# A change to a kernel

A Trainium2 kernel in raw Bass. Each change is traced through the code before it is run; then its result is given, and at the end why.

## The inputs

The reference program's inputs, by name, type and shape:

~~~text
x: float32 [1250, 512]
src: int32 [21250]
dst: int32 [21250]
edge_attr_64: float32 [21250, 64]
edge_type_32: int32 [21250]
edge_weight1: float32 [21250, 1]
L0_gnn_bases: float32 [8, 512, 512]
L0_gnn_w_comp: float32 [32, 8]
L0_gnn_h_bias: float32 [512]
L1_gnn_W1: float32 [1088, 512]
L1_gnn_b1: float32 [512]
L1_gnn_W2: float32 [512, 512]
L1_gnn_b2: float32 [512]
L1_gnn_W3: float32 [1024, 512]
L1_gnn_b3: float32 [512]
L1_gnn_W4: float32 [512, 512]
L1_gnn_b4: float32 [512]
L1_gnn_gamma: float32 [512]
L1_gnn_beta: float32 [512]
~~~

## The kernel

This version passes the check below. Parts that the changes do not touch are left out, as marked.

~~~python
from contextlib import ExitStack
import concourse.bass as bass
from concourse import mybir
F32 = mybir.dt.float32
F32R = mybir.dt.float32r
I32 = mybir.dt.int32
ALU = mybir.AluOpType
ACT = mybir.ActivationFunctionType
AX_X = mybir.AxisListType.X
P = 128
N = 1250
E = 21250
D = 512
KC = D // P
ED = 64
R = 32
NB = 8
NP = 125
NT = N // NP
TG = 4
GROUPS = -(-E // (P * TG * 2)) * 2
T = GROUPS * TG
EPAD = T * P
FULL = E // P
REST = E - FULL * P
# ... lines 26 to 31 stand in the diff
CHUNKS = T // TCH
U_MAX = 1e18
EPS = 1e-5
def wait(eng, sem, value):
    if not (isinstance(value, int) and value <= 0):
# ... lines 37 to 55 stand in the diff
        def psum(stack, name, shape):
            return stack.enter_context(nc.psum_tensor(name, shape, F32))
        def sem(stack, name):
            return stack.enter_context(nc.semaphore(name))
        src_idx = sbuf(whole, "src_idx", [P, T], I32)
        dst_idx = sbuf(whole, "dst_idx", [P, T], I32)
# ... lines 62 to 67 stand in the diff
        layer0 = whole.enter_context(ExitStack())
        coef = sbuf(layer0, "coef", [P, T + TG, NB])
        with ExitStack() as st:
            norm_sb = sbuf(st, "norm_sb", [P, T])
            wc = sbuf(st, "wc", [R, NB])
            etype_b = sbuf(st, "etype_b", [R, 2, TCH * P], I32)
# ... lines 74 to 79 stand in the diff
            far = sbuf(st, "far", [P, 2])
            far1 = sbuf(st, "far1", [P, 1])
# ... lines 82 to 88 left out
            base_ps = psum(st, "base_ps", [P, 512])
# ... lines 90 to 94 left out
            made = sem(st, "made")
            pads = sem(st, "pads")
            consts = sem(st, "consts")
            base_done = sem(st, "base_done")
# ... lines 99 to 102 left out
            hot = sem(st, "hot")
# ... lines 104 to 110 left out
            with nc.Block() as block:
                @block.sync
                def _(eng):
                    eng.dma_start(dst_idx[:, :], dst_t).then_inc(idx_in, 16)
                    eng.dma_start(x1[:, :, :], x_v).then_inc(x_in, 16)
                    eng.dma_start(src_idx[:, :], src_t).then_inc(idx_in, 16)
                    eng.dma_start(norm_sb[:, :], norm_t).then_inc(idx_in, 16)
                    eng.dma_start(wc[:, :], w_comp).then_inc(idx_in, 16)
                    for c in range(CHUNKS):
                        wait(eng, hot, c - 1)
# ... lines 121 to 127 left out
                def _(eng):
                    eng.memset(ident[:, :], 0.0).then_inc(made, 1)
                    eng.wait_ge(made, 1)
                    eng.affine_select(out=ident[:, :], in_=ident[:, :], compare_op=ALU.not_equal,
                                      fill=1.0, base=0, pattern=[[-1, P]], channel_multiplier=1)\
                        .then_inc(made, 1)
# ... lines 134 to 139 stand in the diff
                    eng.memset(dst_rel[:, T:T + TG], -1.0).then_inc(consts, 1)
                    eng.memset(coef[:, T:T + TG, :], 0.0).then_inc(consts, 1)
                    eng.memset(far[:, :], 0.0).then_inc(consts, 1)
                    eng.memset(eps[:, :], EPS).then_inc(consts, 1)
                    eng.wait_ge(idx_in, 64)
                    eng.tensor_scalar(dst_row[:, :], dst_idx[:, :], 0.0, None, ALU.max)\
# ... lines 146 to 153 stand in the diff
                    for t in range(NT):
                        eng.wait_ge(stat, t + 1)
                        eng.bn_aggr(mv[:, t, :], stats[:, t, :]).then_inc(stat, 1)
# ... lines 157 to 162 stand in the diff
                    eng.wait_ge(check, 2)
                    eng.tensor_tensor(off[:, :], off[:, :], off[:, :], ALU.mult).then_inc(check, 1)
                    eng.wait_ge(check, 3)
                    eng.wait_ge(consts, 5)
                    eng.reduce_max(far[:, 0:1], off[:, 0:FULL], axis=AX_X).then_inc(check, 1)
                    if REST:
                        eng.reduce_max(far[0:REST, 1:2], off[0:REST, FULL:FULL + 1], axis=AX_X)\
                            .then_inc(check, 1)
                    eng.wait_ge(check, 4 + (REST > 0))
                    eng.reduce_max(far1[:, :], far[:, :], axis=AX_X).then_inc(check, 1)
                    eng.wait_ge(far_t, 1)
                    eng.reduce_max(wide_f[:, 0:1], far_ps[0:1, 0:P], axis=AX_X).then_inc(flag_at, 1)
# ... lines 175 to 180 left out
                    for t in range(NT):
                        eng.tensor_scalar(h0[:, t, :], x1[:, t, :], mv[:, t, 0:1], rstd[:, t:t + 1],
                                          ALU.subtract, ALU.mult).then_inc(norm_at, 1)
# ... lines 184 to 202 left out
                def _(eng):
# ... lines 204 to 210 left out
                    for c in range(CHUNKS):
                        eng.wait_ge(hot, c + 1)
                        wait(eng, coef_at, c - 1)
# ... lines 214 to 224 left out
        with ExitStack() as st:
            G = sbuf(st, "G", [P, KC, NB, NPAD])
            with ExitStack() as st2:
                scatter_layer0(nc, st2, sbuf, psum, sem, G, h0_rows, src_idx, dst_idx, dst_row,
                               dst_rel, coef, iota, wide)
            with ExitStack() as st2:
                apply_bases(nc, st2, sbuf, psum, sem, G, bases, h_bias, x1)
        layer0.close()
        with ExitStack() as st:
# ... lines 234 to 249 stand in the diff
    idx = sbuf(st, "l0_idx", [P, ROWS], I32)
    S = sbuf(st, "S", [P, ROWS, NB, WN])
    ps = psum(st, "l0_ps", [P, BANKS, KC * NB * WN])
# ... lines 253 to 264 left out
    def gather(eng, i, q, rows_free, per_tile, carry):
        if q % TG == 0:
            half = slice(q, q + TG)
            for k in range(q, q + TG):
                wait(eng, rows_in[k], 16 * i)
            eng.tensor_copy(idx[:, half], src_idx[:, bass.ds(ROWS * i + q, TG)]).then_inc(idx_at, 1)
# ... lines 271 to 276 left out
    def gathers(eng, rows_free, per_tile):
        carry = carrier(eng, pool_turns)
# ... lines 279 to 298 left out
    with nc.Block() as block:
        @block.gpsimd
        def _(eng):
            general = eng.value_load(wide[0:1, 0:1], min_val=0, max_val=1)
# ... lines 303 to 307 left out
        def _(eng):
            general = eng.value_load(wide[0:1, 0:1], min_val=0, max_val=1)
# ... lines 310 to 318 left out
            with eng.Else():
                eng.sem_inc(w_mm, ROWS * WINDOWS)
                carry = carrier(eng, pe_turns)
# ... lines 322 to 331 left out
        def _(eng):
            general = eng.value_load(wide[0:1, 0:1], min_val=0, max_val=1)
# ... lines 334 to 368 left out
def apply_bases(nc, st, sbuf, psum, sem, G, bases, h_bias, x1):
# ... lines 370 to 372 left out
    bias = sbuf(st, "bias0", [NP, D])
    ps = psum(st, "b_ps", [P, 8, D])
# ... lines 375 to 381 left out
    with nc.Block() as block:
# ... lines 383 to 393 left out
        def _(eng):
            for m in range(2 * pieces):
# ... lines 396 to 398 left out
                for k in range(ROUND):
# ... lines 400 to 402 left out
                    mm = eng.matmul(ps[0:NP, t % 8, :], G[:, c, b, t * NP:(t + 1) * NP],
# ... lines 404 to 407 left out
        def _(eng):
            eng.wait_ge(bias_in, 16)
            for t in range(NT):
                eng.wait_ge(used, pieces * (t // ROUND + 1))
                eng.tensor_tensor(x1[:, t, :], x1[:, t, :], ps[0:NP, t % 8, :], ALU.add)\
# ... lines 413 to 419 stand in the diff
    mv = sbuf(st, "mv1", [NP, NT, 2])
# ... lines 421 to 427 stand in the diff
    eps_at = sem(st, "eps1_at")
    stat = sem(st, "stat1")
    std_at = sem(st, "std1_at")
    norm_at = sem(st, "norm1_at")
    h_at = sem(st, "h1_at")
    tp_done = sem(st, "tp1_done")
# ... lines 434 to 439 stand in the diff
        def _(eng):
            for a in range(2):
                eng.dma_start(w1ab[:, a, :, :],
# ... lines 443 to 452 stand in the diff
        def _(eng):
            eng.memset(eps[:, :], EPS).then_inc(eps_at, 1)
            for t in range(NT):
                eng.bn_stats(stats[:, t, :], x1[:, t, :]).then_inc(stat, 1)
# ... lines 457 to 462 left out
            for t in range(NT):
                eng.tensor_scalar(h1[:, t, :], x1[:, t, :], mv[:, t, 0:1], rstd[:, t:t + 1],
                                  ALU.subtract, ALU.mult).then_inc(norm_at, 1)
# ... lines 466 to 480 stand in the diff
                .then_inc(std_at, 1)
            for t in range(NT):
                eng.wait_ge(tp_done, t + 1)
# ... lines 484 to 489 stand in the diff
                eng.wait_ge(h_at, t + 1)
                wait(eng, ht_at, t - 1)
                for c in range(KC):
                    mm = eng.transpose(tp[:, t % 2, c * P:c * P + NP], h1[:, t, c * P:(c + 1) * P],
                                       ident[0:NP, 0:NP])
                mm.then_inc(tp_done, 1)
            transposes(0)
            eng.wait_ge(w_in, 48)
            for t in range(NT):
# ... lines 499 to 501 left out
                for a in range(2):
                    if a == 0:
                        wait(eng, ab_at, 2 * (t - 1))
                    for c in range(KC):
# ... lines 506 to 516 stand in the diff
    h_hi = sbuf(st, "h_hi", [P, 2, D], F32R)
    h_lo = sbuf(st, "h_lo", [P, 2, D], F32R)
# ... lines 519 to 531 stand in the diff
    pg = psum(st, "pg", [P, 2, D])
    w_in = sem(st, "w2_in")
# ... lines 534 to 544 stand in the diff
    cut1 = sem(st, "cut1")
    ln1 = sem(st, "ln1")
    tanh1 = sem(st, "tanh1")
    hid = sem(st, "hid")
    exp2 = sem(st, "exp2")
    cut2 = sem(st, "cut2")
    ln2 = sem(st, "ln2")
    tanh2 = sem(st, "tanh2")
    msg = sem(st, "msg")
    t_mm = sem(st, "t_mm")
# ... lines 555 to 557 left out
    z2_at = sem(st, "z2_at")
    one_at = sem(st, "one_at")
    sum_mm = sem(st, "sum_mm")
# ... lines 561 to 568 left out
    def grp(i, d):
        return 2 * i + d
    def tile(i, d, k):
        return 2 * TG * i + TG * d + k
# ... lines 573 to 579 stand in the diff
        with eng.Fori(0, (hi - lo + 1) // 2, 1) as i:
            for p in range(2):
                step(i, lo + p, None)
        for j in range(hi + 1, last + 1):
            step(0, j, j)
    def there(j, d):
        return j is None or 0 <= j + d < GROUPS
    def pe_program(eng, general):
        carry = carrier(eng, pe_turns)
# ... lines 589 to 599 stand in the diff
            wait(eng, lo_at, tile(i, d, k) - 1)
            for c in range(KC):
                mm = eng.transpose(pt[:, k % 2, c * P:(c + 1) * P],
                                   U1[:, d % 2, k * D + c * P:k * D + (c + 1) * P], ident[:, :])
            mm.then_inc(t_mm, 1)
        def hidden_products(i, d, k):
            eng.wait_ge(lo_at, tile(i, d, k) + 1)
            wait(eng, z2_at, tile(i, d, k) - 1)
            n = 0
            for c in range(KC):
                for part, w in ((h_hi, w2_hi), (h_hi, w2_lo), (h_lo, w2_hi)):
                    mm = eng.matmul(pz2[:, k % 2, :], part[:, k % 2, c * P:(c + 1) * P], w[:, c, :],
                                    start=(n == 0), stop=(n == 3 * KC - 1))
                    n += 1
            mm.then_inc(z2_mm, 1)
# ... lines 615 to 619 left out
        def sum_products(i, d, k):
            if k == 0:
                eng.wait_ge(msg, grp(i, d) + 1)
            t = tile(i, d, k)
            if not general:
                eng.wait_ge(one_at, t + 1)
                eng.wait_ge(sum_at, t + 1)
                window_products(d % 2, k).then_inc(sum_mm, 1)
            else:
                carry()
                with eng.Fori(0, WINDOWS, 1) as w:
# ... lines 631 to 703 stand in the diff
        def cut(u, i, d, exp, done):
            eng.wait_ge(exp, grp(i, d) + 1)
            eng.tensor_scalar(u[:, d % 2, :], u[:, d % 2, :], U_MAX, None, ALU.min).then_inc(done, 1)
        def times(u, z, i, d, tanh, done):
            eng.wait_ge(tanh, grp(i, d) + 1)
            eng.tensor_tensor(u[:, d % 2, :], u[:, d % 2, :], z[:, d % 2, :], ALU.mult)\
                .then_inc(done, 1)
        def lo_part(i, d, k):
            eng.wait_ge(hi_at, tile(i, d, k) + 1)
            eng.tensor_tensor(h_lo[:, k % 2, :], pt[:, k % 2, :], h_hi[:, k % 2, :].bitcast(F32),
                              ALU.subtract).then_inc(lo_at, 1)
        def second_preactivation(i, d, k):
            t = tile(i, d, k)
            if k == 0:
                wait(eng, msg, grp(i, d - 1))
            eng.wait_ge(z2_mm, t + 1)
# ... lines 720 to 725 stand in the diff
                eng.tensor_scalar(one[:, d % 2, k, :], iota[:, :], dst_rel[:, bass.ds(t, 1)],
                                  None, ALU.is_equal).then_inc(one_at, 1)
        def add_window(k, base):
            window = aggt[:, :, bass.ds(base, WN)]
            return eng.tensor_tensor(window, window,
                                     pg[:, k % 2, 0:KC * WN].rearrange("p (c n) -> p c n", c=KC),
                                     ALU.add)
        def sum_up(i, d, k):
            t = tile(i, d, k)
            s = d % 2
            if not general:
                eng.wait_ge(sum_mm, t + 1)
                eng.wait_ge(sum_at, 2 + t)
                start = eng.snap(starts[k], min_val=0, max_val=N - 1)
                add_window(k, start).then_inc(sum_at, 1)
            else:
                eng.wait_ge(g_at, t * WINDOWS + 1)
                eng.tensor_copy(node[:, :], dst_idx[:, bass.ds(t, 1)]).then_inc(g_node, 1)
                with eng.Fori(0, WINDOWS, 1) as w:
                    n = t * WINDOWS + w
                    eng.wait_ge(g_node, n + t + 1)
                    eng.tensor_scalar(one[:, s, k, :], iota[:, :], node[:, :], None,
                                      ALU.is_equal).then_inc(g_one, 1)
                    eng.wait_ge(g_one, n + 1)
                    eng.tensor_scalar(node[:, :], node[:, :], -float(WN), None, ALU.add)\
                        .then_inc(g_node, 1)
                    eng.wait_ge(g_mm, n + 1)
# ... lines 753 to 794 stand in the diff
        raw2 = U2[:, 0, :].rearrange("p (c n) -> p c n", c=KC)
        rawc = U2[:, 1, 0:D]
        eng.tensor_copy(w2_hi[:, :, :], raw2).then_inc(w_split, 1)
        eng.tensor_copy(wc_hi[:, :], rawc).then_inc(w_split, 1)
# ... lines 799 to 843 stand in the diff
            program(eng, 0)
        with eng.Else():
            program(eng, 1)
    with nc.Block() as block:
        @block.sync
        def _(eng):
            eng.dma_start(U2[:, 0, :].rearrange("p (c n) -> p c n", c=KC),
                          w2.rearrange("(c p) n -> p c n", p=P)).then_inc(w_in, 16)
            eng.dma_start(b2b[:, :], b2.partition_broadcast(P)).then_inc(w_in, 16)
# ... lines 853 to 873 stand in the diff
        @block.scalar
        def _(eng):
            act_program(eng, 0)
        @block.vector
        def _(eng):
            branch(eng, dve_program)
def node_mlp(nc, st, sbuf, psum, sem, x1, h1, h1t, aggt, ident, w3, b3, w4, b4, gamma, beta, out_v):
    w3s = sbuf(st, "w3s", [P, 2 * KC, D])
    w4s = sbuf(st, "w4s", [P, KC, D])
    rows = sbuf(st, "rows5", [NP, 4, D])
# ... lines 884 to 899 left out
    cut = sem(st, "cut")
# ... lines 901 to 916 left out
    with nc.Block() as block:
# ... lines 918 to 928 left out
        def _(eng):
            eng.wait_ge(w_in, 96)
            def first(t):
                wait(eng, z_at, t - 1)
                for c in range(2 * KC):
                    lhs = (h1t if c < KC else aggt)[:, c % KC, t * NP:(t + 1) * NP]
# ... lines 935 to 977 left out
        def _(eng):
# ... lines 979 to 1011 left out
            for t in range(NT):
                eng.tensor_scalar(h1[:, t, :], h1[:, t, :], mv[:, t, 0:1], rstd[:, t:t + 1],
                                  ALU.subtract, ALU.mult).then_inc(f1, 1)
                eng.wait_ge(f1, t + 1)
                eng.tensor_tensor(h1[:, t, :], h1[:, t, :], rows[:, 2, :], ALU.mult).then_inc(f2, 1)
                eng.tensor_tensor(x1[:, t, :], x1[:, t, :], rows[:, 3, :], ALU.add).then_inc(f3, 1)
                eng.wait_ge(f2, t + 1)
                eng.wait_ge(f3, t + 1)
                eng.tensor_tensor(x1[:, t, :], x1[:, t, :], h1[:, t, :], ALU.add).then_inc(f4, 1)
def kernel(x, src, dst, edge_attr_64, edge_type_32, edge_weight1, L0_gnn_bases, L0_gnn_w_comp,
# ... lines 1022 to 1026 left out
    def padded(a, fill):
        a = np.asarray(a).reshape(E)
        return np.concatenate([a, np.full(EPAD - E, fill, a.dtype)])
    def by_tile(a, fill):
        return np.ascontiguousarray(padded(a, fill).reshape(T, P).T)
# ... lines 1032 to 1038 stand in the diff
        "b4": L1_gnn_b4, "gamma": L1_gnn_gamma, "beta": L1_gnn_beta,
    }
    nc = bacc.Bacc("TRN2", target_bir_lowering=False, num_devices=1)
    arrays, args = {}, []
    for name, a in given.items():
        a = np.ascontiguousarray(a)
        arrays[f"in_{name}"] = a
        args.append(nc.dram_tensor(f"in_{name}", a.shape, mybir.dt.from_np(a.dtype),
                                   kind="ExternalInput").ap())
    args.append(nc.dram_tensor("out_0", (N, D), F32, kind="ExternalOutput").ap())
# ... lines 1049 to 1051 left out
~~~

## The check

Each version is built for the chip and then run in the instruction-level simulator with its race detector on. The run must end, and the outputs must be finite and agree with the reference within bounds. A version can fail by a data race, a semaphore race, a deadlock, NaN or inf, wrong values, a read of memory that it has not written, or a refusal by the build. The simulator fills memory that was never written with NaN and refuses most reads of bytes that still belong to an earlier tile. The race detector takes semaphore waits and drains, with what follows from them, as order. Queue order serves between TensorE's matmuls and transposes, except in the row-tile case below; on another engine it does not order a compute instruction's write after an earlier compute instruction's read, whatever the distance. It also counts as data races, when nothing orders them, two engines on one PSUM bank and 32-partition quadrant, reads included; two matmuls from different row tiles of one tiling mode into one bank and quadrant; and two Pool instructions in which different Q7 cores both read or both write the same 16 partitions, the cores being counted from each operand's start partition. A wait on an engine's compute instruction covers its earlier compute instructions. Most reads of SBUF or PSUM bytes last written under another tensor's name are refused, padding included.

## Change 1, to the kernel above

~~~diff
--- before.py
+++ after.py
@@ -26,6 +26,7 @@
 WN = 16
 WINDOWS = -(-N // WN)
 NPAD = N + WN
+BR = ED
 ROWS = 8
 BANKS = 4
 TCH = 21
@@ -37,19 +38,17 @@
         eng.wait_ge(sem, value)
 def carrier(eng, turns):
     return lambda: eng.sem_inc(turns, 1)
-def gnn_kernel(nc, x, src_t, dst_t, etype, norm_t, edge_attr, bases, w_comp, h_bias, w1, b1, w2, b2,
+def gnn_kernel(nc, x, src_t, dst_t, dst_e, etype, norm_t, edge_attr, bases, w_comp, h_bias, w1, b1, w2, b2,
                w3, b3, w4, b4, gamma, beta, out):
     h0_rows = nc.dram_tensor("h0_rows", [N, D], F32, kind="Internal").ap()
     xa_rows = nc.dram_tensor("xa_rows", [N, D], F32, kind="Internal").ap()
-    xb_rows = nc.dram_tensor("xb_rows", [N, D], F32, kind="Internal").ap()
+    xb_parts = nc.dram_tensor("xb_parts", [NPAD, 2, D], F32, kind="Internal").ap()
     by_tile = "(t p) f -> p t f"
     x_v = x.rearrange(by_tile, p=NP)
     out_v = out.rearrange(by_tile, p=NP)
     h0_v = h0_rows.rearrange(by_tile, p=NP)
     xa_v = xa_rows.rearrange(by_tile, p=NP)
-    xb_v = xb_rows.rearrange(by_tile, p=NP)
-    def row_over_partitions(v, parts):
-        return v.rearrange("(a f) -> a f", a=1).partition_broadcast(parts) if 0 else v.partition_broadcast(parts)
+    xb_v = xb_parts[0:N, :, :].rearrange("(t p) h f -> p t h f", p=NP)
     with ExitStack() as whole:
         def sbuf(stack, name, shape, dt=F32):
             return stack.enter_context(nc.sbuf_tensor(name, shape, dt))
@@ -62,6 +61,7 @@
         dst_row = sbuf(whole, "dst_row", [P, T], I32)
         dst_rel = sbuf(whole, "dst_rel", [P, T + TG])
         wide = sbuf(whole, "wide", [1, 1], I32)
+        win_node = sbuf(whole, "win_node", [P, T])
         iota = sbuf(whole, "iota", [P, WN])
         ident = sbuf(whole, "ident", [P, P])
         x1 = sbuf(whole, "x1", [NP, NT, D])
@@ -74,6 +74,8 @@
             type_hot = sbuf(st, "type_hot", [R, 2, TCH * P])
             rel_id_i = sbuf(st, "rel_id_i", [R, 1], I32)
             rel_id = sbuf(st, "rel_id", [R, 1])
+            half_i = sbuf(st, "half_i", [P, 1], I32)
+            half_f = sbuf(st, "half_f", [P, 1])
             ones = sbuf(st, "ones", [1, P])
             base_f = sbuf(st, "base_f", [1, T])
             off = sbuf(st, "off", [P, T])
@@ -134,6 +136,7 @@
                     eng.iota(iota[:, :], [[1, WN]], base=0, channel_multiplier=0,
                              allow_small_or_imprecise_dtypes=True).then_inc(made, 1)
                     eng.iota(rel_id_i[:, :], [[0, 1]], base=0, channel_multiplier=1).then_inc(made, 1)
+                    eng.iota(half_i[:, :], [[0, 1]], base=0, channel_multiplier=1).then_inc(made, 1)
                 @block.vector
                 def _(eng):
                     eng.memset(ones[:, :], 1.0).then_inc(consts, 1)
@@ -146,8 +149,12 @@
                         .then_inc(base_done, 1)
                     eng.wait_ge(base_done, 1)
                     eng.tensor_copy(base_f[:, :], dst_row[0:1, :]).then_inc(base_done, 1)
-                    eng.wait_ge(made, 4)
+                    eng.wait_ge(made, 5)
                     eng.tensor_copy(rel_id[:, :], rel_id_i[:, :]).then_inc(base_done, 1)
+                    eng.tensor_scalar(half_i[:, :], half_i[:, :], 1, None, ALU.logical_shift_right)\
+                        .then_inc(base_done, 1)
+                    eng.wait_ge(base_done, 4)
+                    eng.tensor_copy(half_f[:, :], half_i[:, :]).then_inc(base_done, 1)
                     eng.wait_ge(x_in, 16)
                     for t in range(NT):
                         eng.bn_stats(stats[:, t, :], x1[:, t, :]).then_inc(stat, 1)
@@ -157,6 +164,10 @@
                     eng.wait_ge(base_at, 1)
                     eng.tensor_tensor(dst_rel[:, 0:T], dst_idx[:, :], base_ps[:, 0:T], ALU.subtract)\
                         .then_inc(check, 1)
+                    eng.wait_ge(base_done, 5)
+                    eng.tensor_scalar(win_node[BR:BR + 2 * WN, :], base_ps[BR:BR + 2 * WN, 0:T],
+                                      half_f[BR:BR + 2 * WN, :], -BR / 2, ALU.add, ALU.add)\
+                        .then_inc(base_done, 1)
                     eng.wait_ge(check, 1)
                     eng.tensor_scalar(off[:, :], dst_rel[:, 0:T], -(WN - 1) / 2, None, ALU.add)\
                         .then_inc(check, 1)
@@ -234,16 +245,15 @@
             h1 = sbuf(st, "h1", [NP, NT, D])
             h1t = sbuf(st, "h1t", [P, KC, N])
             with ExitStack() as st2:
-                node_products(nc, st2, sbuf, psum, sem, x1, h1, h1t, ident, w1, b1, xa_v, xb_v)
+                node_products(nc, st2, sbuf, psum, sem, x1, h1, h1t, ident, w1, b1, xa_v, xb_v,
+                              xb_parts)
             aggt = sbuf(st, "aggt", [P, KC, NPAD])
             with ExitStack() as st2:
-                edge_mlp(nc, st2, sbuf, psum, sem, aggt, xa_rows, xb_rows, edge_attr, w1, w2, b2,
-                         src_idx, dst_idx, dst_row, dst_rel, iota, ident, wide)
+                edge_mlp(nc, st2, sbuf, psum, sem, aggt, xa_rows, xb_parts, edge_attr, w1, w2, b2,
+                         src_idx, dst_idx, dst_e, dst_row, dst_rel, win_node, iota, ident, wide)
             with ExitStack() as st2:
                 node_mlp(nc, st2, sbuf, psum, sem, x1, h1, h1t, aggt, ident, w3, b3, w4, b4, gamma,
                          beta, out_v)
-def gather_ahead(eng, idx_sem, slot, table, first):
-    eng.tensor_copy(slot, table[:, bass.ds(first, TG)]).then_inc(idx_sem, 1)
 def scatter_layer0(nc, st, sbuf, psum, sem, G, h0_rows, src_idx, dst_idx, dst_row, dst_rel, coef,
                    iota, wide):
     rows = sbuf(st, "rows", [P, ROWS, D])
@@ -413,7 +423,7 @@
                     .then_inc(got, 1)
                 eng.wait_ge(got, t + 1)
                 eng.tensor_tensor(x1[:, t, :], x1[:, t, :], bias[:, :], ALU.add).then_inc(x1_at, 1)
-def node_products(nc, st, sbuf, psum, sem, x1, h1, h1t, ident, w1, b1, xa_v, xb_v):
+def node_products(nc, st, sbuf, psum, sem, x1, h1, h1t, ident, w1, b1, xa_v, xb_v, xb_parts):
     w1ab = sbuf(st, "w1ab", [P, 2, KC, D])
     b1b = sbuf(st, "b1b", [NP, D])
     stats = sbuf(st, "stats1", [NP, NT, 6])
@@ -421,7 +431,10 @@
     std = sbuf(st, "std1", [NP, NT])
     rstd = sbuf(st, "rstd1", [NP, NT])
     eps = sbuf(st, "eps1", [NP, 1])
-    rows_ab = sbuf(st, "rows_ab", [NP, 2, 2, D])
+    rows_a = sbuf(st, "rows_a", [NP, 2, D])
+    rows_b = sbuf(st, "rows_b", [NP, 2, D])
+    parts_b = sbuf(st, "parts_b", [NP, 2, 2, D], F32R)
+    pad_b = sbuf(st, "pad_b", [WN, 2, D], F32R)
     tp = psum(st, "tp1", [P, 2, D])
     ps = psum(st, "ab_ps", [P, 4, D])
     w_in = sem(st, "w1_in")
@@ -434,6 +447,9 @@
     ht_at = sem(st, "h1t_at")
     ab_mm = sem(st, "ab_mm")
     ab_at = sem(st, "ab_at")
+    parts_at = sem(st, "parts_at")
+    pad_at = sem(st, "pad_at")
+    pad_out = sem(st, "pad_out")
     ab_out = [sem(st, f"ab_out{i}") for i in range(2)]
     with nc.Block() as block:
         @block.sync
@@ -443,10 +459,15 @@
                               w1[a * D:(a + 1) * D, :].rearrange("(c p) n -> p c n", p=P))\
                     .then_inc(w_in, 16)
             eng.dma_start(b1b[:, :], b1.partition_broadcast(NP)).then_inc(w_in, 16)
-            for t in range(NT):
-                eng.wait_ge(ab_at, 2 * t + 2)
-                eng.dma_start(xa_v[:, t, :], rows_ab[:, t % 2, 0, :]).then_inc(ab_out[t % 2], 16)
-                eng.dma_start(xb_v[:, t, :], rows_ab[:, t % 2, 1, :]).then_inc(ab_out[t % 2], 16)
+            eng.wait_ge(pad_at, 2)
+            eng.dma_start(xb_parts[N:NPAD, :, :], pad_b[:, :, :].bitcast(F32)).then_inc(pad_out, 16)
+            for t in range(NT):
+                eng.wait_ge(ab_at, 2 * t + 1)
+                eng.dma_start(xa_v[:, t, :], rows_a[:, t % 2, :]).then_inc(ab_out[t % 2], 16)
+                eng.wait_ge(parts_at, 2 * t + 2)
+                eng.dma_start(xb_v[:, t, :, :], parts_b[:, t % 2, :, :].bitcast(F32))\
+                    .then_inc(ab_out[t % 2], 16)
+            eng.wait_ge(pad_out, 16)
             for s in range(2):
                 eng.wait_ge(ab_out[s], 32 * (NT // 2))
         @block.vector
@@ -466,15 +487,31 @@
                 eng.wait_ge(norm_at, 2 + t)
                 eng.tensor_scalar(h1[:, t, :], h1[:, t, :], 0.0, None, ALU.max).then_inc(h_at, 1)
             eng.wait_ge(w_in, 48)
+            eng.memset(rows_b[:, 0, :], 0.0).then_inc(pad_at, 1)
+            eng.wait_ge(pad_at, 1)
+            eng.tensor_copy(pad_b[:, :, :], rows_b[0:WN, 0, :].unsqueeze(1).to_broadcast([WN, 2, D]))\
+                .then_inc(pad_at, 1)
+            eng.wait_ge(pad_at, 2)
             for t in range(NT):
                 eng.wait_ge(ab_mm, 2 * t + 2)
                 if t >= 2:
                     eng.wait_ge(ab_out[t % 2], 32 * (t // 2))
-                eng.tensor_copy(rows_ab[:, t % 2, 0, :], ps[0:NP, 2 * (t % 2), :]).then_inc(ab_at, 1)
-                eng.tensor_tensor(rows_ab[:, t % 2, 1, :], ps[0:NP, 2 * (t % 2) + 1, :], b1b[:, :],
+                eng.tensor_copy(rows_a[:, t % 2, :], ps[0:NP, 2 * (t % 2), :]).then_inc(ab_at, 1)
+                wait(eng, parts_at, 2 * (t - 1))
+                eng.tensor_tensor(rows_b[:, t % 2, :], ps[0:NP, 2 * (t % 2) + 1, :], b1b[:, :],
                                   ALU.add).then_inc(ab_at, 1)
+                eng.wait_ge(parts_at, 2 * t + 1)
+                eng.tensor_tensor(parts_b[:, t % 2, 1, :], rows_b[:, t % 2, :],
+                                  parts_b[:, t % 2, 0, :].bitcast(F32), ALU.subtract)\
+                    .then_inc(parts_at, 1)
         @block.scalar
         def _(eng):
+            def high_part(t):
+                eng.wait_ge(ab_at, 2 * t + 2)
+                if t >= 2:
+                    eng.wait_ge(ab_out[t % 2], 32 * (t // 2))
+                eng.activation(parts_b[:, t % 2, 0, :], rows_b[:, t % 2, :], ACT.Copy)\
+                    .then_inc(parts_at, 1)
             eng.wait_ge(stat, 2 * NT)
             eng.wait_ge(eps_at, 1)
             eng.activation(std[:, :], mv[:, :, 1:2].squeeze(2), ACT.Sqrt, bias=eps[:, :])\
@@ -484,6 +521,9 @@
                 eng.activation(h1t[:, :, t * NP:(t + 1) * NP],
                                tp[:, t % 2, 0:KC * P].rearrange("p (c n) -> p c n", c=KC)[:, :, 0:NP],
                                ACT.Copy).then_inc(ht_at, 1)
+                if t > 0:
+                    high_part(t - 1)
+            high_part(NT - 1)
         @block.tensor
         def _(eng):
             def transposes(t):
@@ -506,11 +546,11 @@
                         mm = eng.matmul(ps[0:NP, 2 * (t % 2) + a, :], h1t[:, c, t * NP:(t + 1) * NP],
                                         w1ab[:, a, c, :], start=(c == 0), stop=(c == KC - 1))
                     mm.then_inc(ab_mm, 1)
-def edge_mlp(nc, st, sbuf, psum, sem, aggt, xa_rows, xb_rows, edge_attr, w1, w2, b2, src_idx,
-             dst_idx, dst_row, dst_rel, iota, ident, wide):
+def edge_mlp(nc, st, sbuf, psum, sem, aggt, xa_rows, xb_parts, edge_attr, w1, w2, b2, src_idx,
+             dst_idx, dst_e, dst_row, dst_rel, win_node, iota, ident, wide):
     GF = TG * D
     X = sbuf(st, "X", [P, 2, GF])
-    XB = sbuf(st, "XB", [P, 2, GF])
+    XB = sbuf(st, "XB", [P, 2, D])
     U1 = sbuf(st, "U1", [P, 2, GF])
     X2 = sbuf(st, "X2", [P, 2, GF])
     U2 = sbuf(st, "U2", [P, 2, GF])
@@ -519,13 +559,15 @@
     w2_hi = sbuf(st, "w2_hi", [P, KC, D], F32R)
     w2_lo = sbuf(st, "w2_lo", [P, KC, D], F32R)
     wc_hi = sbuf(st, "wc_hi", [P, D], F32R)
-    wc_lo = sbuf(st, "wc_lo", [P, D], F32R)
     ea = sbuf(st, "ea", [P, 2, TG * P])
-    ea_s = sbuf(st, "ea_s", [P, 2, TG * P], F32R)
+    ea_hl = sbuf(st, "ea_hl", [P, 2, TG * P], F32R)
+    ea_n = sbuf(st, "ea_n", [P, 2, TG * P], F32R)
+    dst_b = sbuf(st, "dst_b", [P, 2, TG * P], I32)
+    wx = sbuf(st, "wx", [P, TG, D], F32R)
     b2b = sbuf(st, "b2b", [P, D])
     one = sbuf(st, "one", [P, 2, TG, WN])
     idx_a = sbuf(st, "idx_a", [P, 2, TG], I32)
-    idx_b = sbuf(st, "idx_b", [P, 2, TG], I32)
+    idx_b = sbuf(st, "idx_b", [P, 1], I32)
     pz1 = psum(st, "pz1", [P, 2, D])
     pt = psum(st, "pt", [P, 2, D])
     pz2 = psum(st, "pz2", [P, 2, D])
@@ -534,11 +576,14 @@
     w_split = sem(st, "w_split")
     ea_in = [sem(st, f"ea_in{i}") for i in range(2)]
     a_in = [sem(st, f"a_in{i}") for i in range(2)]
-    b_in = [sem(st, f"b_in{i}") for i in range(2)]
+    b_in = sem(st, "b_in")
     ia_at = sem(st, "ia_at")
     ib_at = sem(st, "ib_at")
+    wx_in = [sem(st, f"wx_in{i}") for i in range(TG)]
     ea_at = sem(st, "ea_at")
+    hot_at = sem(st, "hot_at")
     xb_at = sem(st, "xb_at")
+    x_at = sem(st, "x_at")
     z1_mm = sem(st, "z1_mm")
     z1_at = sem(st, "z1_at")
     exp1 = sem(st, "exp1")
@@ -573,7 +618,7 @@
     def count(i, d, per=16):
         return per * i + per * (d // 2 + 1)
     def steps(eng, step, first, last):
-        lo, hi = 1, GROUPS - 4
+        lo, hi = 3, GROUPS - 5
         hi -= (hi - lo + 1) % 2
         for j in range(first, lo):
             step(0, j, j)
@@ -589,11 +634,16 @@
         def edge_products(i, d, k):
             s = d % 2
             if k == 0:
-                eng.wait_ge(ea_at, 2 * grp(i, d) + 2)
+                eng.wait_ge(ea_at, 3 * grp(i, d) + 3)
+                if not general:
+                    eng.wait_ge(hot_at, grp(i, d) + 1)
             wait(eng, z1_at, tile(i, d, k) - 1)
-            lhs = ea_s[:, s, k * P:(k + 1) * P]
-            eng.matmul(pz1[:, k % 2, :], lhs, wc_hi[:, :], start=True, stop=False)
-            eng.matmul(pz1[:, k % 2, :], lhs, wc_lo[:, :], start=False, stop=True).then_inc(z1_mm, 1)
+            eng.matmul(pz1[:, k % 2, :], ea_hl[:, s, k * P:(k + 1) * P], wc_hi[:, :], start=True,
+                       stop=False)
+            eng.wait_ge(wx_in[k], 16 * grp(i, d) + 16)
+            rows = ED if general else BR + 2 * WN
+            eng.matmul(pz1[:, k % 2, :], ea_n[0:rows, s, k * P:(k + 1) * P], wx[0:rows, k, :],
+                       start=False, stop=True).then_inc(z1_mm, 1)
         def transposes(i, d, k):
             if k == 0:
                 eng.wait_ge(hid, grp(i, d) + 1)
@@ -631,73 +681,96 @@
                     eng.wait_ge(g_one, t * WINDOWS + w + 1)
                     window_products(d % 2, k).then_inc(g_mm, 1)
         def step(i, d, j):
-            for k in range(TG):
-                if there(j, 1):
-                    transposes(i, d + 1, k)
-                if k == 0 and there(j, 0):
-                    hidden_products(i, d, TG - 1)
-                if k > 0 and there(j, 1):
-                    hidden_products(i, d + 1, k - 1)
-                if k >= 2 and there(j, -1):
-                    sum_products(i, d - 1, 2 * k - 4)
-                    sum_products(i, d - 1, 2 * k - 3)
-                if k >= 2 and there(j, 3):
-                    edge_products(i, d + 3, 2 * k - 4)
-                    edge_products(i, d + 3, 2 * k - 3)
-        eng.wait_ge(w_split, 6)
-        steps(eng, step, -3, GROUPS)
+            if there(j, -2):
+                sum_products(i, d - 2, 0)
+                sum_products(i, d - 2, 1)
+                sum_products(i, d - 2, 2)
+            if there(j, 3):
+                edge_products(i, d + 3, 0)
+                edge_products(i, d + 3, 1)
+            if there(j, 0):
+                hidden_products(i, d, 3)
+            if there(j, 1):
+                transposes(i, d + 1, 1)
+            if there(j, -2):
+                sum_products(i, d - 2, 3)
+            if there(j, 1):
+                hidden_products(i, d + 1, 0)
+                transposes(i, d + 1, 2)
+            if there(j, 3):
+                edge_products(i, d + 3, 2)
+            if there(j, 1):
+                transposes(i, d + 1, 3)
+                hidden_products(i, d + 1, 1)
+                hidden_products(i, d + 1, 2)
+            if there(j, 3):
+                edge_products(i, d + 3, 3)
+            if there(j, 2):
+                transposes(i, d + 2, 0)
+        eng.wait_ge(w_split, 7)
+        steps(eng, step, -3, GROUPS + 1)
     def act_program(eng, general):
-        def act(func, u, group, s, source=None, bias=0.0):
-            return eng.activation(u[:, s, :], (u if source is None else source)[:, s, :], func, bias=bias)
+        def act(func, u, d, source=None, bias=0.0):
+            return eng.activation(u[:, d % 2, :], (u if source is None else source)[:, d % 2, :], func,
+                                  bias=bias)
+        def exp_1(i, d):
+            eng.wait_ge(z1_at, tile(i, d, TG))
+            wait(eng, t_mm, tile(i, d - 1, 0))
+            act(ACT.Exp, U1, d, X).then_inc(exp1, 1)
+        def exp_2(i, d):
+            eng.wait_ge(z2_at, tile(i, d, TG))
+            wait(eng, sum_mm, tile(i, d - 1, 0))
+            act(ACT.Exp, U2, d, X2).then_inc(exp2, 1)
+        def ln(u, i, d, cut, done):
+            eng.wait_ge(cut, grp(i, d) + 1)
+            act(ACT.Ln, u, d, bias=1.0).then_inc(done, 1)
+        def tanh(u, i, d, ln, done):
+            eng.wait_ge(ln, grp(i, d) + 1)
+            act(ACT.Tanh, u, d).then_inc(done, 1)
         def hi_part(i, d, k):
             t = tile(i, d, k)
             eng.wait_ge(t_mm, t + 1)
             wait(eng, z2_mm, t - 1)
             eng.activation(h_hi[:, k % 2, :], pt[:, k % 2, :], ACT.Copy).then_inc(hi_at, 1)
         def step(i, d, j):
-            if there(j, 1):
-                eng.wait_ge(ln1, grp(i, d + 1) + 1)
-                act(ACT.Tanh, U1, None, (d + 1) % 2).then_inc(tanh1, 1)
+            if there(j, 0):
+                hi_part(i, d, 3)
             if there(j, -1):
-                eng.wait_ge(ln2, grp(i, d - 1) + 1)
-                act(ACT.Tanh, U2, None, (d - 1) % 2).then_inc(tanh2, 1)
+                tanh(U2, i, d - 1, ln2, tanh2)
             if there(j, 1):
                 hi_part(i, d + 1, 0)
             if there(j, 2):
-                eng.wait_ge(z1_at, tile(i, d + 2, TG))
-                wait(eng, t_mm, tile(i, d + 1, 0))
-                act(ACT.Exp, U1, None, d % 2, X).then_inc(exp1, 1)
+                exp_1(i, d + 2)
+                ln(U1, i, d + 2, cut1, ln1)
             if there(j, 1):
                 hi_part(i, d + 1, 1)
             if there(j, 0):
-                eng.wait_ge(z2_at, tile(i, d, TG))
-                if not (j is not None and j - 2 < 0):
-                    eng.wait_ge(sum_mm, tile(i, d - 1, 0))
-                act(ACT.Exp, U2, None, d % 2, X2).then_inc(exp2, 1)
-            if there(j, 2):
-                eng.wait_ge(cut1, grp(i, d + 2) + 1)
-                act(ACT.Ln, U1, None, d % 2, bias=1.0).then_inc(ln1, 1)
+                exp_2(i, d)
             if there(j, 1):
                 hi_part(i, d + 1, 2)
+            if there(j, 2):
+                tanh(U1, i, d + 2, ln1, tanh1)
             if there(j, 0):
-                eng.wait_ge(cut2, grp(i, d) + 1)
-                act(ACT.Ln, U2, None, d % 2, bias=1.0).then_inc(ln2, 1)
-            if there(j, 1):
-                hi_part(i, d + 1, 3)
+                ln(U2, i, d, cut2, ln2)
         steps(eng, step, -2, GROUPS)
     def dve_program(eng, general):
         starts = [eng.alloc_register(f"l1_start{general}{k}") for k in range(TG)]
-        def split_attributes(i, d):
+        def window_rows(i, d):
             s = d % 2
-            eng.wait_ge(ea_in[s], count(i, d, 32))
+            eng.wait_ge(ea_in[s], count(i, d, 48))
             wait(eng, z1_mm, tile(i, d - 1, 0))
-            eng.tensor_copy(ea_s[:, s, :], ea[:, s, :]).then_inc(ea_at, 1)
-            eng.wait_ge(ea_at, 2 * grp(i, d) + 1)
-            eng.tensor_tensor(ea_s[ED:P, s, :], ea[ED:P, s, :], ea_s[ED:P, s, :].bitcast(F32),
-                              ALU.subtract).then_inc(ea_at, 1)
+            hot = slice(BR, BR + 2 * WN)
+            for k in range(TG):
+                cols = slice(k * P, (k + 1) * P)
+                op = eng.tensor_scalar(ea_n[hot, s, cols], dst_b[hot, s, cols],
+                                       win_node[hot, bass.ds(tile(i, d, k), 1)], None,
+                                       ALU.is_equal)
+            op.then_inc(hot_at, 1)
         def preactivation(i, d, k):
-            if k == 0:
-                eng.wait_ge(xb_at, grp(i, d) + 1)
+            if k == 0 and general:
+                eng.wait_ge(x_at, grp(i, d) + 1)
+            if k == 0 and not general:
+                eng.wait_ge(a_in[d % 2], count(i, d, 64))
             eng.wait_ge(z1_mm, tile(i, d, k) + 1)
             own = X[:, d % 2, k * D:(k + 1) * D]
             eng.tensor_tensor(own, own, pz1[:, k % 2, :], ALU.add).then_inc(z1_at, 1)
@@ -720,6 +793,8 @@
             eng.tensor_tensor(X2[:, d % 2, k * D:(k + 1) * D], pz2[:, k % 2, :], b2b[:, :], ALU.add)\
                 .then_inc(z2_at, 1)
         def one_hots(i, d):
+            if general:
+                return
             wait(eng, sum_mm, tile(i, d - 1, 0))
             for k in range(TG):
                 t = tile(i, d, k)
@@ -753,42 +828,50 @@
                     add_window(k, w * WN).then_inc(g_at, 1)
                 eng.sem_inc(sum_mm, 1)
         def step(i, d, j):
-            if there(j, -1) and not general:
-                eng.reg_load(starts, dst_row[0:1, bass.ds(tile(i, d - 1, 0), TG)])
+            if there(j, -2) and not general:
+                eng.reg_load(starts, dst_row[0:1, bass.ds(tile(i, d - 2, 0), TG)])
+            if there(j, 2):
+                preactivation(i, d + 2, 0)
+            if there(j, 0):
+                lo_part(i, d, 1)
+                second_preactivation(i, d, 0)
+            if there(j, -1):
+                cut(U2, i, d - 1, exp2, cut2)
+            if there(j, 0):
+                lo_part(i, d, 2)
+            if there(j, 2):
+                preactivation(i, d + 2, 1)
             if there(j, 1):
                 times(U1, X, i, d + 1, tanh1, hid)
             if there(j, 2):
-                for k in range(TG):
-                    preactivation(i, d + 2, k)
-            if there(j, 3):
-                split_attributes(i, d + 3)
+                preactivation(i, d + 2, 2)
+                preactivation(i, d + 2, 3)
             if there(j, 0):
-                second_preactivation(i, d, TG - 1)
+                second_preactivation(i, d, 1)
+            if there(j, -2):
+                sum_up(i, d - 2, 0)
+            if there(j, 0):
+                lo_part(i, d, 3)
+            if there(j, -2):
+                sum_up(i, d - 2, 1)
             if there(j, 1):
                 lo_part(i, d + 1, 0)
+            if there(j, 0):
+                second_preactivation(i, d, 2)
+            if there(j, -2):
+                sum_up(i, d - 2, 2)
+            if there(j, 2):
+                cut(U1, i, d + 2, exp1, cut1)
             if there(j, -1):
                 times(U2, X2, i, d - 1, tanh2, msg)
-            if there(j, 1):
-                lo_part(i, d + 1, 1)
-                second_preactivation(i, d + 1, 0)
-            if there(j, 2):
-                cut(U1, i, d + 2, exp1, cut1)
-            if there(j, 1):
-                lo_part(i, d + 1, 2)
-                second_preactivation(i, d + 1, 1)
             if there(j, 0):
-                cut(U2, i, d, exp2, cut2)
+                second_preactivation(i, d, 3)
             if there(j, -1):
-                sum_up(i, d - 1, 0)
-                sum_up(i, d - 1, 1)
-            if there(j, 1):
-                lo_part(i, d + 1, 3)
-                second_preactivation(i, d + 1, 2)
-            if there(j, -1):
-                sum_up(i, d - 1, 2)
-                sum_up(i, d - 1, 3)
-            if there(j, 0) and not general:
-                one_hots(i, d)
+                one_hots(i, d - 1)
+            if there(j, 4):
+                window_rows(i, d + 4)
+            if there(j, -2):
+                sum_up(i, d - 2, 3)
         eng.memset(aggt[:, :, :].rearrange("p c n -> p (c n)"), 0.0)\
             .then_inc(g_at if general else sum_at, 1 if general else 2)
         eng.wait_ge(w_in, 64)
@@ -799,45 +882,64 @@
         eng.wait_ge(w_split, 2)
         eng.tensor_tensor(w2_lo[:, :, :], raw2, w2_hi[:, :, :].bitcast(F32), ALU.subtract)\
             .then_inc(w_split, 2)
-        eng.tensor_tensor(wc_lo[:, :], rawc, wc_hi[:, :].bitcast(F32), ALU.subtract)\
-            .then_inc(w_split, 2)
-        steps(eng, step, -3, GROUPS)
-    def pool_program(eng):
+        for k in range(TG):
+            low = eng.tensor_tensor(wx[0:ED, k, :], rawc[0:ED, :], wc_hi[0:ED, :].bitcast(F32),
+                                    ALU.subtract)
+        low.then_inc(w_split, 3)
+        steps(eng, step, -4, GROUPS + 1)
+    def pool_program(eng, general):
         carry = carrier(eng, pool_turns)
-        def rows_of(i, d, slot, idx, table, rows, done, idx_sem):
+        xb_rows = xb_parts.rearrange("n h f -> n (h f)")
+        def rows_of_edges(i, d):
             s = d % 2
-            if not isinstance(i, int) or d >= 2:
-                eng.wait_ge(done[s], count(i, d - 2, 64))
-            eng.tensor_copy(idx[:, s, :], table[:, bass.ds(tile(i, d, 0), TG)]).then_inc(idx_sem, 1)
-            eng.wait_ge(idx_sem, grp(i, d) + 1)
+            if d >= 2:
+                eng.wait_ge(a_in[s], count(i, d - 2, 64))
+            eng.tensor_copy(idx_a[:, s, :], src_idx[:, bass.ds(tile(i, d, 0), TG)]).then_inc(ia_at, 1)
+            eng.wait_ge(ia_at, grp(i, d) + 1)
+            wait(eng, hid, grp(i, d) - 1)
             carry()
             for k in range(TG):
-                eng.indirect_dma_start(slot[:, s, k * D:(k + 1) * D], None, rows,
-                                       bass.IndirectOffsetOnAxis(ap=idx[:, s, k:k + 1], axis=0))\
-                    .then_inc(done[s], 16)
-        def rows_a(i, d):
-            wait(eng, hid, grp(i, d) - 1)
-            rows_of(i, d, X, idx_a, src_idx, xa_rows, a_in, ia_at)
-        def rows_b(i, d):
-            wait(eng, xb_at, grp(i, d) - 1)
-            rows_of(i, d, XB, idx_b, dst_row, xb_rows, b_in, ib_at)
-        def add_b(i, d):
+                eng.indirect_dma_start(X[:, s, k * D:(k + 1) * D], None, xa_rows,
+                                       bass.IndirectOffsetOnAxis(ap=idx_a[:, s, k:k + 1], axis=0))\
+                    .then_inc(a_in[s], 16)
+            if general:
+                add_rows_of_nodes(i, d)
+        def add_rows_of_nodes(i, d):
             s = d % 2
             eng.wait_ge(a_in[s], count(i, d, 64))
-            eng.wait_ge(b_in[s], count(i, d, 64))
-            eng.tensor_tensor(X[:, s, :], X[:, s, :], XB[:, s, :], ALU.add).then_inc(xb_at, 1)
-        rows_b(0, 0)
+            for k in range(TG):
+                t = tile(i, d, k)
+                eng.tensor_copy(idx_b[:, :], dst_row[:, bass.ds(t, 1)]).then_inc(ib_at, 1)
+                eng.wait_ge(ib_at, t + 1)
+                carry()
+                eng.indirect_dma_start(XB[:, :, :].rearrange("p h f -> p (h f)"), None, xb_rows,
+                                       bass.IndirectOffsetOnAxis(ap=idx_b[:, :], axis=0))\
+                    .then_inc(b_in, 16)
+                eng.wait_ge(b_in, 16 * t + 16)
+                own = X[:, s, k * D:(k + 1) * D]
+                for h in range(2):
+                    eng.tensor_tensor(own, own, XB[:, h, :], ALU.add).then_inc(xb_at, 1)
+                    eng.wait_ge(xb_at, 2 * t + h + 1)
+            eng.sem_inc(x_at, 1)
+        def left_sides(i, d):
+            s = d % 2
+            eng.wait_ge(ea_in[s], count(i, d, 48))
+            wait(eng, z1_mm, tile(i, d - 1, 0))
+            eng.tensor_copy(ea_hl[:, s, :], ea[:, s, :]).then_inc(ea_at, 1)
+            eng.tensor_copy(ea_n[0:ED, s, :], ea[0:ED, s, :]).then_inc(ea_at, 1)
+            eng.wait_ge(ea_at, 3 * grp(i, d) + 1)
+            eng.tensor_tensor(ea_hl[ED:P, s, :], ea[ED:P, s, :], ea_hl[ED:P, s, :].bitcast(F32),
+                              ALU.subtract).then_inc(ea_at, 1)
+        def step(i, d):
+            rows_of_edges(i, d)
+            left_sides(i, d + 1)
+        left_sides(0, 0)
         for d in range(3):
-            rows_a(0, d)
-            rows_b(0, d + 1)
-            add_b(0, d)
+            step(0, d)
         with eng.Fori(0, (GROUPS - 4) // 2, 1) as i:
-            for d in (3, 4):
-                rows_a(i, d)
-                rows_b(i, d + 1)
-                add_b(i, d)
-        rows_a(0, GROUPS - 1)
-        add_b(0, GROUPS - 1)
+            step(i, 3)
+            step(i, 4)
+        rows_of_edges(0, GROUPS - 1)
     def branch(eng, program):
         general = eng.value_load(wide[0:1, 0:1], min_val=0, max_val=1)
         with eng.If(general == 0):
@@ -853,21 +955,36 @@
             for half in range(2):
                 eng.dma_start(U2[half * ED:(half + 1) * ED, 1, 0:D], w1[2 * D:2 * D + ED, :])\
                     .then_inc(w_in, 16)
+            starts = [eng.alloc_register(f"wx_start{k}") for k in range(TG)]
             def attributes(i, d):
                 s = d % 2
-                wait(eng, ea_at, 2 * grp(i, d - 1))
+                wait(eng, ea_at, 3 * grp(i, d - 1))
+                wait(eng, hot_at, grp(i, d - 1))
+                cols = bass.ds(tile(i, d, 0) * P, TG * P)
                 for half in range(2):
-                    eng.dma_start(ea[half * ED:(half + 1) * ED, s, :],
-                                  edge_attr[:, bass.ds(tile(i, d, 0) * P, TG * P)])\
+                    eng.dma_start(ea[half * ED:(half + 1) * ED, s, :], edge_attr[:, cols])\
                         .then_inc(ea_in[s], 16)
+                eng.dma_start(dst_b[BR:BR + 2 * WN, s, :], dst_e[cols].partition_broadcast(2 * WN))\
+                    .then_inc(ea_in[s], 16)
+            def windows(i, d):
+                eng.reg_load(starts, dst_row[0:1, bass.ds(tile(i, d, 0), TG)])
+                for k in range(TG):
+                    wait(eng, z1_mm, tile(i, d - 1, k) + 1)
+                    start = eng.snap(starts[k], min_val=0, max_val=N - 1)
+                    eng.dma_start(wx[BR:BR + 2 * WN, k, :].bitcast(F32),
+                                  xb_parts[bass.ds(start, WN), :, :].rearrange("n h f -> (n h) f"))\
+                        .then_inc(wx_in[k], 16)
             attributes(0, 0)
             attributes(0, 1)
+            for d in range(2):
+                windows(0, d)
             with eng.Fori(0, GROUPS // 2 - 1, 1) as i:
-                attributes(i, 2)
-                attributes(i, 3)
+                for d in (2, 3):
+                    attributes(i, d)
+                    windows(i, d)
         @block.gpsimd
         def _(eng):
-            pool_program(eng)
+            branch(eng, pool_program)
         @block.tensor
         def _(eng):
             branch(eng, pe_program)
@@ -1032,7 +1149,7 @@
     attr = np.zeros((ED, EPAD), np.asarray(edge_attr_64).dtype)
     attr[:, :E] = np.asarray(edge_attr_64).T
     given = {
-        "x": x, "src_t": by_tile(src, 0), "dst_t": by_tile(dst, -1), "etype": padded(edge_type_32, 0),
+        "x": x, "src_t": by_tile(src, 0), "dst_t": by_tile(dst, -1), "dst_e": padded(dst, -1), "etype": padded(edge_type_32, 0),
         "norm_t": by_tile(edge_weight1, 0), "edge_attr": attr, "bases": L0_gnn_bases,
         "w_comp": L0_gnn_w_comp, "h_bias": L0_gnn_h_bias, "w1": L1_gnn_W1, "b1": L1_gnn_b1,
         "w2": L1_gnn_W2, "b2": L1_gnn_b2, "w3": L1_gnn_W3, "b3": L1_gnn_b3, "w4": L1_gnn_W4,
~~~

### Trace

1. Hunks in order.
- `BR = ED` = 64. New input `dst_e`; `xb_rows` becomes `xb_parts` [1266, 2, 512].
- New SBUF `win_node`, `half_i`, `half_f`; a fifth `made` increment; `base_done` now counts to 6; `win_node[64:96]` is written from `base_ps`.
- `node_products`: `rows_a`, `rows_b`, `parts_b`, `pad_b` (last two F32R); semaphores `parts_at`, `pad_at`, `pad_out`; ScalarE `high_part`.
- `edge_mlp`: `XB` shrinks, `wc_lo` and `ea_s` go; `ea_hl`, `ea_n`, `dst_b`, `wx` come; semaphores `wx_in[k]`, `hot_at`, `x_at`.
- `steps`: `lo, hi = 3, GROUPS - 5`. All three `step` orders are rewritten.
- `edge_products` has its second matmul on `ea_n`/`wx` now; `window_rows` replaces `split_attributes`.
- Pool gains `left_sides`; the sync queue gains the `dst_b` load and `windows`.

2. Sizes. GROUPS = ceil(21250/1024)·2 = 42, T = 168. `hi` = 37, 37−3+1 = 35 is odd, so `hi` = 36; the loop covers j = 3..36, and d+4 ≤ 40 stays in range. The tail starts at 37 under `there`.

3. `half_i`. `made`: memset 1, affine_select 2, iotas 3, 4, 5, so `wait_ge(made, 5)` covers the write. `base_done`: 1, 2, 3, shift 4, copy 5. `wait_ge(base_done, 4)` and `5` order the two reads. The TensorE wait on `base_done` is left out. `logical_shift_right` with immediate 1 on int32: the Trainium skill, "DVE: scalar operands, raw-bit mode, write accounting and state across instructions", says shifts are exact in raw-bit mode, with the immediate taken as raw bits. How the builder encodes `1` is not printed. `win_node` at partition 64+q is base + (64+q)>>1 − 32 = base + q>>1, which matches `(n h) f` rows. All operands start at partition 64.

4. `parts_at` is incremented by ScalarE and VectorE. ScalarE's increment for t follows `ab_at ≥ 2t+2`, which VectorE produces after `wait(parts_at, 2(t−1))`. For t=1 that wait is skipped. Can `high_part(1)` increment before VectorE's subtract of t=0? `ab_at` 4 comes from the add of t=1, issued after subtract(0) on VectorE; by the check's rule, a wait on a later instruction covers earlier ones. So the sequence is Act 1, DVE 2, Act 3, and so on.

5. `rows_b` reuse. The add at t=2 overwrites slot 0, read by subtract(0) and `high_part(0)`; `wait(parts_at, 2)` closes both. The memset and broadcast read are closed by `pad_at` 1 and 2. `parts_b` slot reuse waits `ab_out[t%2] ≥ 32·(t//2)` on both engines. A cycle through ScalarE? `high_part(t−1)` follows the copy of tile t, which needs transposes(t); lines 499 to 501, which place these against the matmuls of t−1, are left out.

6. TensorE against VectorE, startup. `w_split`: 1+1+2+3 = 7, matching the wait. PE j=−3: `edge_products(0,0..3)`; k=2 needs `z1_at ≥ 1`, given in DVE j=−2. `hot_at ≥ 1` comes in DVE j=−4, `hot_at ≥ 2` at the end of DVE j=−3. DVE j=−2 does the four preactivations of group 0, then `cut(U1,0)` needs `exp1` (Act j=−2, `z1_at ≥ 4`): met. `window_rows(2)` needs `z1_mm ≥ 4`: met.

7. Steady state, DVE step j against PE step j−1. `preactivation(j+2,0)` needs PE's `edge_products(j+2,0)`, after `sum_products(j−3,0..2)`, which need `msg`, `one_at` and `sum_at` from DVE j−2: met. PE's `sum_products(j−3,3)` needs `sum_at ≥ t+1`, given by `sum_up(j−3,1)` in DVE j−1. `lo_part(j,1)` needs `hi_part(j,1)` in Act j−1, behind `ln(U1,j+1)`, whose `cut1` comes from DVE j−1. `hidden_products(j−1,3)` needs `lo_part(j−1,3)` from DVE j−1. `transposes(j+1,0)` needs `hid` from `times(U1,j+1)`, which needs `tanh1` in Act j−1, behind `exp_2(j−1)` and `hi_part(j,2)`; `transposes(j,2)` needs `lo_part(j,0)` of DVE j−1. `preactivation(j+2,3)` needs PE's `edge_products(j+2,3)`, behind `hidden_products(j,2)`, which needs `lo_part(j,2)` and `z2_at` of tile (j,0), both earlier in DVE j. No cycle appears.

8. Sync queue. `attributes(g)` waits `ea_at ≥ 3(g−1)` and `hot_at ≥ g−1`, the readers of group g−2 in the same slot. `windows(g)` waits `z1_mm ≥ tile(g−1,k)+1`, the last read of `wx[64:96,k]`. For g=0 the values are −3, −2, −1, 0, all skipped. Order: attr 0, attr 1, win 0, win 1, attr 2. Attr 2 follows PE group 0; `window_rows(2)` and `left_sides(2)` wait on it, and PE group 0 tile 3 needs only DVE j=−2's early preactivations. `wx_in[k]` has one DMA in flight. Start ≤ 1249 plus 16 is 1265 ≤ 1266, pad rows written by `pad_b`.

9. `ea_in[s]` is 48 per group, `count(i,d,48)` agrees; the next three DMAs on that slot follow both waiters through step 8's waits.

10. Pool order: left 0, rows 0, left 1, …, left 41 (i=18, d=5), rows 41. `rows_of_edges(g)` waits `hid ≥ g−1`, from `times(U1,g−2)` in DVE g−3; DVE needs `a_in` of g at step g−2. `left_sides(g+1)` must precede PE step g−2; it needs `z1_mm` through g−1. Met. `idx_a` reuse is closed by `a_in` of g−2.

11. The three Pool instructions of `left_sides`. The first writes `ea_hl[0:128]`, the second `ea_n[0:64]`; both read `ea` from start partition 0, so the same cores. The third is `tensor_tensor(ea_hl[64:128], ea[64:128], …)`, start partition 64: counted from the start, cores 0..3 handle partitions 64..127, which cores 4..7 read and wrote in the first copy. `wait_ge(ea_at, 3g+1)` orders it after that copy: the previous group's three increments are covered by `z1_mm` only for g−2, but Pool increments arrive one per instruction from one engine, so 3g+1 names the first copy. The second copy touches partitions 0..63 only, disjoint from the third. Across groups the slots differ, and same-slot reuse is ordered by `z1_mm`. The Trainium skill, "GPSIMD Engine Reference", warns that consecutive Pool instructions are no barrier; this wait is the one it asks for.

12. PSUM and tiling. The second matmul now has 96 rows from partition 0, the first 128; both start at row 0 and accumulate into one `pz1` bank in queue order. `pz1` reuse waits `z1_at ≥ t−1`. `pt` is read by ScalarE then VectorE under `hi_at`, and rewritten under `lo_at`.

13. Slot reuse after reordering. `exp_2(g)` overwrites `U2` of g−2 after `sum_mm ≥ tile(g−1,0)`; `one_hots` uses the same wait. `X2` rewrite waits `msg ≥ g−1`, given by `times(U2,g−2)` in DVE g−1. `reg_load(starts)` for group j−2 precedes its four `sum_up`. `ea_n[64:96]` rewrite waits `z1_mm` through g−2.

14. Values. Products: hi·Wh + lo·Wh, then hi·Wl plus one-hot × (xb hi, xb lo); lo·Wl is dropped, second order. Padded edges have `dst_e` = −1 and match nothing. The general branch issues no `hot_at` hazard on narrow data, though `window_rows` still runs there. Space: `XB` −12 KiB, `wc_lo` −2, added 4+4+8 and 0.7: growth under 3 KiB; the total cannot be formed.

15. Open operand questions: Pool writing F32R, the DMA into `wx[...].bitcast(F32)` later read as F32R, a register-offset pointer scalar with int32 input. A float32r destination would be a cast, which the DMA into `wx` avoids by the bitcast. On the rest the Trainium skill does not say.

16. Weighing. No printed line yields a race, a cycle or an unwritten read. The residual risks are a build refusal over step 15 or the shift, then a race-detector finding on Pool. The riskiest new access is the DMA overwrite of `wx[64:96,k]`, closed by `wait(eng, z1_mm, tile(i, d - 1, k) + 1)`. The version is expected to pass.

Verdict before the run: it passes the check (chance of passing: 57 in 100).

### Result

The version failed with a data race.

~~~text
RaceCondition: Serialization hazard (Pool instruction with Q7 core 0 reading SBUF partitions 64-79 then Pool instruction with Q7 core 4 reading SBUF partitions 64-79): the earlier instruction is Pool instruction #223 and engine Pool is only synchronized with Pool instructions through #221 when the current instruction issues; two Q7 cores both reading, or both writing, the same 16 SBUF partitions at the same time can corrupt data and hang the Pool engine (seen on trn2 hardware). Make the Pool engine wait for the earlier instruction's completion before it issues the current one.
Earlier instruction:
I-2881 :  PL TensorTensor wait:S[ea_at]>=1 out=[dt.float32r@ea_hl_set+65536:[[1024, 64], [1, 512]]] in=[dt.float32@ea_set+65536:[[1024, 64], [1, 512]], dt.float32@ea_hl_set+65536:[[1024, 64], [1, 512]]] op=AluOpType.subtract  update:S[ea_at]++1
Current instruction:
I-2882 :  PL TensorCopy out=[dt.int32@idx_a_set:[[8, 128], [1, 4]]] in=[dt.int32@src_idx_set:[[168, 128], [1, 4]]]  update:S[ia_at]++1
~~~

## Why change 1 failed

Another version passed the same check. Against the failing version:

~~~diff
--- before.py
+++ after.py
@@ -925,10 +925,11 @@
             s = d % 2
             eng.wait_ge(ea_in[s], count(i, d, 48))
             wait(eng, z1_mm, tile(i, d - 1, 0))
+            carry()
             eng.tensor_copy(ea_hl[:, s, :], ea[:, s, :]).then_inc(ea_at, 1)
             eng.tensor_copy(ea_n[0:ED, s, :], ea[0:ED, s, :]).then_inc(ea_at, 1)
-            eng.wait_ge(ea_at, 3 * grp(i, d) + 1)
-            eng.tensor_tensor(ea_hl[ED:P, s, :], ea[ED:P, s, :], ea_hl[ED:P, s, :].bitcast(F32),
+            eng.wait_ge(ea_at, 3 * grp(i, d) + 2)
+            eng.tensor_tensor(ea_hl[0:ED, s, :], ea[0:ED, s, :], ea_n[0:ED, s, :].bitcast(F32),
                               ALU.subtract).then_inc(ea_at, 1)
         def step(i, d):
             rows_of_edges(i, d)
~~~

`left_sides(0, 0)` ends on Pool with `tensor_tensor(ea_hl[ED:P, s, :], ea[ED:P, s, :], …)` (I-2881). It starts at partition 64, so the checker has core 0 reading partitions 64-79. `rows_of_edges(0, 0)` follows. With `d` = 0 it skips `if d >= 2` and issues `tensor_copy(idx_a[:, s, :], src_idx[…])` (I-2882) with no wait. That copy starts at partition 0, so core 4 reads 64-79. The last wait, `ea_at >= 1`, reaches #221, and the subtract is #223.

The rule comes from the check and the message: two unordered Pool instructions race when different cores read the same 16 partitions, even in different tensors. In the earlier kernel this subtract ran on VectorE, in `split_attributes`.

The repair moves the subtract to `0:ED`, so its operands start at partition 0 and the cores agree. It reads the high part from `ea_n[0:ED]`, hence `3 * grp(i, d) + 2`. Both halves of `wc_hi` hold the same `w1` rows, so swapping high and low keeps the product. The hazard is removed, not hidden. `carry()` adds no wait.

The message cites corruption and hangs on trn2; this kernel was not run on a chip.

The trace in hindsight. Step 11 found the shifted mapping, "cores 0..3 handle partitions 64..127", and tested it only against the two copies before the subtract. It closed with "Across groups the slots differ, and same-slot reuse is ordered by `z1_mm`". That assumes Pool hazards go by shared bytes, while the check's rule goes by partitions and cores.

No step set the subtract against the instruction that follows it on Pool. Step 10 had already listed "left 0, rows 0", and `rows_of_edges` shows no wait ahead of the 128-partition `idx_a` copy when `d` is 0.

Step 16's "No printed line yields a race" is false: both instructions are printed. Step 7 also misplaces one dependence: `sum_products(j−3,2)` needs `sum_at` from `sum_up(j−3,0)`, which runs in DVE j−1, not j−2. That is still ahead of DVE j, so no cycle follows. The trace named no second fault, and its loop bounds, `w_split` total and space sum recount correctly.

To carry over. When an instruction whose operands start at a nonzero partition moves onto Pool, compare it with the Pool instructions before and after it, across helper functions and whatever tensors they touch. Under this check, partitions read by both, or written by both, from different start partitions need a wait or an explicit drain that covers the earlier instruction.
